# Phase one degree count: one-hot operands built per group of ten tiles in three slots, with a broadcast comparison for the row index

A Trainium2 kernel in raw Bass, reviewed for correctness before it was run.

## The reference

~~~python
import numpy as np
import jax
import jax.numpy as jnp
def _softmax(x, axis=-1):
    return jax.nn.softmax(x, axis=axis)
def _gelu(x):
    return jax.nn.gelu(x, approximate=True)
def _silu(x):
    return jax.nn.silu(x)
def _sigmoid(x):
    return jax.nn.sigmoid(x)
def _layernorm(x, axis=-1, eps=1e-05):
    m = jnp.mean(x, axis=axis, keepdims=True)
    v = jnp.var(x, axis=axis, keepdims=True)
    return (x - m) / jnp.sqrt(v + eps)
def _scatter_add(tgt, idx, src, axis=0):
    return tgt.at[idx].add(src)
def _segment_sum(src, seg, n):
    return jax.ops.segment_sum(src, seg, n)
kernel_name = 'mk_gnn_preln_d2_gnn_r32_a035f3'
def setup_inputs(seed: int=0):
    np.random.seed(seed)
    _w = jnp.asarray
    def _rec_inputs():
        import jax
        import jax.numpy as jnp
        _gk = jax.random.key(seed)
        x = -0.000202 + 1 * jax.random.normal(jax.random.fold_in(_gk, 1), (50000, 128), jnp.float32)
        src = jax.random.randint(jax.random.fold_in(_gk, 2), (50000,), 0, 50000, jnp.int32)
        dst = jax.random.randint(jax.random.fold_in(_gk, 3), (50000,), 0, 50000, jnp.int32)
        _o = jnp.argsort(dst, stable=True)
        src = src[_o]
        dst = dst[_o]
        edge_attr_50 = 0.000164634 + 1.0002 * jax.random.normal(jax.random.fold_in(_gk, 11), (50000, 50), jnp.float32)
        edge_weight = jax.random.uniform(jax.random.fold_in(_gk, 13), (50000,), jnp.float32, 0.0, 0.999999)
        return (x, src, dst, edge_attr_50, edge_weight)
    x, src, dst, edge_attr_50, edge_weight = _rec_inputs()
    def _L0_gnn_setup():
        import jax, jax.numpy as jnp
        import numpy as np
        N_NODES = 50000
        N_EDGES = 50000
        D_FEAT = 128
        key = jax.random.key(seed)
        k1, k2, k3 = jax.random.split(key, 3)
        x = jax.random.normal(k1, (N_NODES, D_FEAT), dtype=jnp.float32)
        edge_index = jax.random.randint(k2, (2, N_EDGES), 0, N_NODES, dtype=jnp.int64)
        edge_attr = jax.random.uniform(k3, (N_EDGES,), dtype=jnp.float32)
        return {'x': x, 'edge_index': edge_index, 'edge_attr': edge_attr}
    _L0_gnn_all = _L0_gnn_setup()
    _L0_gnn_in = {k: v for k, v in _L0_gnn_all.items() if k in ()}
    del _L0_gnn_all
    def _L1_gnn_setup():
        import jax, jax.numpy as jnp
        import numpy as np
        N_NODES = 50000
        N_EDGES = 25000
        NODE_DIM = 128
        EDGE_DIM = 50
        HIDDEN_DIM = 128
        def _linear_params(key, fan_in, fan_out):
            kw, kb = jax.random.split(key)
            bound = 1.0 / np.sqrt(fan_in)
            W = jax.random.uniform(kw, (fan_in, fan_out), minval=-bound, maxval=bound, dtype=jnp.float32)
            b = jax.random.uniform(kb, (fan_out,), minval=-bound, maxval=bound, dtype=jnp.float32)
            return (W, b)
        key = jax.random.key(seed)
        ks = jax.random.split(key, 7)
        x = jax.random.normal(ks[0], (N_NODES, NODE_DIM), dtype=jnp.float32)
        edge_index = jax.random.randint(ks[1], (2, N_EDGES), 0, N_NODES, dtype=jnp.int64)
        edge_features = jax.random.normal(ks[2], (N_EDGES, EDGE_DIM), dtype=jnp.float32)
        We1, be1 = _linear_params(ks[3], EDGE_DIM, HIDDEN_DIM)
        We2, be2 = _linear_params(ks[4], HIDDEN_DIM, NODE_DIM)
        Wn1, bn1 = _linear_params(ks[5], NODE_DIM, HIDDEN_DIM)
        Wn2, bn2 = _linear_params(ks[6], HIDDEN_DIM, NODE_DIM)
        return {'x': x, 'edge_index': edge_index, 'edge_features': edge_features, 'We1': We1, 'be1': be1, 'We2': We2, 'be2': be2, 'Wn1': Wn1, 'bn1': bn1, 'Wn2': Wn2, 'bn2': bn2}
    _L1_gnn_all = _L1_gnn_setup()
    _L1_gnn_in = {k: v for k, v in _L1_gnn_all.items() if k in ('We1', 'be1', 'We2', 'be2', 'Wn1', 'bn1', 'Wn2', 'bn2')}
    del _L1_gnn_all
    return {'x': x, 'src': src, 'dst': dst, 'edge_attr_50': edge_attr_50, 'edge_weight': edge_weight, 'L1_gnn_We1': _L1_gnn_in['We1'], 'L1_gnn_be1': _L1_gnn_in['be1'], 'L1_gnn_We2': _L1_gnn_in['We2'], 'L1_gnn_be2': _L1_gnn_in['be2'], 'L1_gnn_Wn1': _L1_gnn_in['Wn1'], 'L1_gnn_bn1': _L1_gnn_in['bn1'], 'L1_gnn_Wn2': _L1_gnn_in['Wn2'], 'L1_gnn_bn2': _L1_gnn_in['bn2']}
def reference(x, src, dst, edge_attr_50, edge_weight, L1_gnn_We1, L1_gnn_be1, L1_gnn_We2, L1_gnn_be2, L1_gnn_Wn1, L1_gnn_bn1, L1_gnn_Wn2, L1_gnn_bn2):
    import jax
    import jax.numpy as jnp
    def _L0_gnn_ref(x, edge_index, edge_attr):
        import jax, jax.numpy as jnp
        import numpy as np
        N_NODES = 50000
        N_EDGES = 50000
        D_FEAT = 128
        row, col = (edge_index[0], edge_index[1])
        num_nodes = x.shape[0]
        deg = jax.ops.segment_sum(jnp.ones_like(edge_attr), row, num_segments=num_nodes)
        deg_inv_sqrt = jnp.where(deg > 0, deg ** (-0.5), 0.0)
        w = deg_inv_sqrt[row] * edge_attr * deg_inv_sqrt[col]
        w = jnp.where(row == col, 0.0, w)
        agg = jax.ops.segment_sum(w[:, None] * x[col], row, num_segments=num_nodes)
        out = agg + (deg_inv_sqrt * deg_inv_sqrt)[:, None] * x
        return out
    def _L1_gnn_ref(x, edge_index, edge_features, We1, be1, We2, be2, Wn1, bn1, Wn2, bn2):
        import jax, jax.numpy as jnp
        import numpy as np
        N_NODES = 50000
        N_EDGES = 25000
        NODE_DIM = 128
        EDGE_DIM = 50
        HIDDEN_DIM = 128
        def _linear_params(key, fan_in, fan_out):
            kw, kb = jax.random.split(key)
            bound = 1.0 / np.sqrt(fan_in)
            W = jax.random.uniform(kw, (fan_in, fan_out), minval=-bound, maxval=bound, dtype=jnp.float32)
            b = jax.random.uniform(kb, (fan_out,), minval=-bound, maxval=bound, dtype=jnp.float32)
            return (W, b)
        src = edge_index[0]
        dst = edge_index[1]
        edge_weights = jax.nn.silu(edge_features @ We1 + be1) @ We2 + be2
        messages = x[src] * edge_weights
        agg = jax.ops.segment_sum(messages, dst, num_segments=x.shape[0])
        out = jax.nn.silu(agg @ Wn1 + bn1) @ Wn2 + bn2
        return x + out
    edge_index = jnp.stack([src, dst])
    h = jnp.maximum(_layernorm(x, axis=-1), 0.0)
    x = x + _L0_gnn_ref(h, edge_index, edge_weight)
    h = jnp.maximum(_layernorm(x, axis=-1), 0.0)
    x = x + _L1_gnn_ref(h, edge_index, edge_attr_50, L1_gnn_We1, L1_gnn_be1, L1_gnn_We2, L1_gnn_be2, L1_gnn_Wn1, L1_gnn_bn1, L1_gnn_Wn2, L1_gnn_bn2)
    return x
_drawn_inputs = setup_inputs
def setup_inputs(seed=0):
    import zlib
    import numpy as np
    out = dict(_drawn_inputs(seed))
    spreads = {}
    factors = {'edge_attr_50': 5.057,
     'L1_gnn_We1': 5.007,
     'L1_gnn_be1': 8.0,
     'L1_gnn_We2': 4.81,
     'L1_gnn_be2': 28.136,
     'L1_gnn_Wn1': 4.574,
     'L1_gnn_bn1': 59.328,
     'L1_gnn_Wn2': 3.973,
     'L1_gnn_bn2': 64.0}
    for name, (base, spread) in spreads.items():
        noise = np.random.default_rng([zlib.crc32(name.encode()), seed]).standard_normal(out[name].shape)
        drawn = base * np.exp(spread * noise) if base else spread * noise
        out[name] = jnp.asarray(drawn.astype(out[name].dtype))
    for name, factor in factors.items():
        out[name] = (out[name] * factor).astype(out[name].dtype)
    return out
~~~

## The kernel before

This version passed the check below.

Parts that the change does not touch are left out, as marked.

~~~python
import concourse.bass as bass
from concourse import mybir
from contextlib import ExitStack
ALU = mybir.AluOpType
ACT = mybir.ActivationFunctionType
F32 = mybir.dt.float32
F16 = mybir.dt.float16
BF16 = mybir.dt.bfloat16
I32 = mybir.dt.int32
N = 50000
D = 128
DE = 50
P = 128
Q = 32
T = N // P
TAIL = N - P * T
K = 10
NG = T // K
PAIRS = K // 2
RING = 6
AHEAD = 4
ZW = 132
EPS = 1e-5
MAGIC = float(0x5F3759DF)
NEWTON = 3
RSQRT_STEPS = 1 + 4 * NEWTON
assert NG * K == T and NG % 2 == 1 and PAIRS > 2
assert RING % 2 == 0 and NG % 2 == 1 and 2 < NG % RING < RING and AHEAD <= RING - 2
class Steps:
    def __init__(self, sem, waited=None):
        self.eng, self.sem, self.start, self.n, self.waited = None, sem, 0, 0, waited
    def link(self, instruction):
        instruction.then_inc(self.sem, 1)
        self.n += 1
        self.eng.wait_ge(self.sem, self.start + self.n)
        if self.waited:
            self.eng.sem_inc(self.waited, 1)
    def enter(self, i, per_turn):
        self.before = self.start + self.n
        self.start, self.n, self.per_turn = i * per_turn + self.before, 0, per_turn
    def leave(self, turns):
        assert self.n == self.per_turn, (self.n, self.per_turn)
        self.start, self.n = self.before + turns * self.per_turn, 0
def build(nc, x, src, dst, src_by_tile, dst_by_tile, attr_t, edge_weight, we1, be1, we2, be2, wn1, bn1, wn2, bn2, out):
    main = P * T
    with ExitStack() as ctx:
        def sb(name, shape, dt=F32):
            return ctx.enter_context(nc.sbuf_tensor(name, shape, dt))
        def sem(name):
            return ctx.enter_context(nc.semaphore(name))
        g_table = nc.dram_tensor("g_table", (N, D), F32).ap()
        z_table = nc.dram_tensor("z_table", (N + P, ZW), F32).ap()
        m_table = nc.dram_tensor("m_table", (N + P, D), F32).ap()
        def rows(table):
# ... lines 55 to 68 left out
        first_rows = sb("first_rows", [3 * Q, P], BF16)
        steps, pool_steps = Steps(sem("dve_steps")), Steps(sem("pool_steps"), sem("pool_waited"))
        def rsqrt(e, steps, y, v, t):
            steps.link(e.tensor_scalar(y.bitcast(I32), v.bitcast(I32), -0.5, MAGIC, ALU.mult, ALU.add))
            for _ in range(NEWTON):
                steps.link(e.tensor_tensor(t, y, y, ALU.mult))
                steps.link(e.tensor_tensor(t, t, v, ALU.mult))
                steps.link(e.tensor_scalar(t, t, -0.5, 1.5, ALU.mult, ALU.add))
                steps.link(e.tensor_tensor(y, y, t, ALU.mult))
        def layernorm_coefficients(e, steps, n, k, eps_d, dis, st, small, scale, shift):
            total, diff, var, room = (small[0:n, m, 0:k] for m in range(4))
            scale, shift, even, odd = scale[0:n, 0:k], shift[0:n, 0:k], st[0:n, 0:k, 0:3], st[0:n, 0:k, 3:6]
            e.tensor_tensor(total, even[:, :, 1], odd[:, :, 1], ALU.add)
            e.tensor_tensor(var, even[:, :, 2], odd[:, :, 2], ALU.add)
            steps.link(e.tensor_tensor(diff, even[:, :, 1], odd[:, :, 1], ALU.subtract))
            e.tensor_scalar(var, var, 1.0 / D, EPS if eps_d is None else 0.0, ALU.mult, ALU.add)
            e.tensor_scalar(total, total, -0.5, 0.0, ALU.mult, ALU.add)
            steps.link(e.tensor_tensor(diff, diff, diff, ALU.mult))
            steps.link(e.tensor_scalar(diff, diff, 0.25, 0.0, ALU.mult, ALU.add))
            if eps_d is not None:
                steps.link(e.tensor_tensor(var, var, eps_d, ALU.add))
            steps.link(e.tensor_tensor(var, var, diff, ALU.add))
            rsqrt(e, steps, scale, var, room)
            if dis is not None:
                steps.link(e.tensor_tensor(scale, scale, dis, ALU.mult))
            return e.tensor_tensor(shift, total, scale, ALU.mult)
        ln_steps = 5 + RSQRT_STEPS
        with ExitStack() as ph:
            hot_q = ph.enter_context(nc.sbuf_tensor("hot_q", [P, K, P], BF16))
            hot_r = ph.enter_context(nc.sbuf_tensor("hot_r", [P, K, T + 1], BF16))
            iota_q = ph.enter_context(nc.sbuf_tensor("iota_q", [P, P], F16))
            iota_r = ph.enter_context(nc.sbuf_tensor("iota_r", [P, T + 1], F16))
            q = ph.enter_context(nc.sbuf_tensor("q", [P, T + 1], F32))
            r = ph.enter_context(nc.sbuf_tensor("r", [P, T + 1], F32))
            t1 = ph.enter_context(nc.sbuf_tensor("t1", [P, T + 1], F32))
            i1 = ph.enter_context(nc.sbuf_tensor("i1", [P, T + 1], I32))
            rest, term = (ph.enter_context(nc.sbuf_tensor(n, [3 * Q, D], F32)) for n in ("rest", "term"))
            qr = ph.enter_context(nc.sbuf_tensor("qr", [P, 2, K], F32))
            deg = ph.enter_context(nc.psum_tensor("deg", [P, 512], F32))
            edges_in, weights_in = ph.enter_context(nc.semaphore("edges_in")), sem("weights_in")
            pads_set, consts_set = ph.enter_context(nc.semaphore("pads_set")), sem("consts_set")
            rows_set = ph.enter_context(nc.semaphore("rows_set"))
            hots_ready = ph.enter_context(nc.semaphore("hots_ready"))
            hots_used = ph.enter_context(nc.semaphore("hots_used"))
            block = ph.enter_context(nc.Block())
            PADS, CONSTS = 3, 9
            @block.sync
            def _(sp):
                sp.wait_ge(pads_set, PADS)
                for held, edges in ((src_i, src), (dst_i, dst), (ew, edge_weight)):
                    sp.dma_start(held[:, 0:T], edges[0:main].rearrange("(p t) -> p t", t=T)).then_inc(edges_in, 16)
                    sp.dma_start(held[0:TAIL, T:T + 1], edges[main:N].rearrange("(p t) -> p t", t=1)).then_inc(edges_in, 16)
                for held, w in ((w1e, we1), (w2e, we2), (w1n, wn1), (w2n, wn2)):
                    sp.dma_start(held[:, :], w[:, :]).then_inc(weights_in, 16)
                for held, b in ((b1e, be1), (b1n, bn1)):
                    sp.dma_start(held[:, :], b.rearrange("(p t) -> p t", t=1)).then_inc(weights_in, 16)
                for held, b in ((b2e, be2), (b2n, bn2)):
                    sp.dma_start(held[:, :], b.partition_broadcast(3 * Q)).then_inc(weights_in, 16)
                sp.wait_ge(weights_in, 16 * 8)
            @block.gpsimd
            def _(pool):
                for held in (src_i, dst_i, ew):
                    nc.gpsimd.memset(held[:, T:T + 1], 0).then_inc(pads_set, 1)
                nc.gpsimd.iota(iota_q[:, :], [[1, P]], base=0, channel_multiplier=0,
                               allow_small_or_imprecise_dtypes=True).then_inc(consts_set, 1)
                nc.gpsimd.iota(iota_r[:, :], [[1, T + 1]], base=0, channel_multiplier=0,
                               allow_small_or_imprecise_dtypes=True).then_inc(consts_set, 1)
                nc.gpsimd.iota(spare_row[:, :], [[0, 1]], base=N, channel_multiplier=1,
                               allow_small_or_imprecise_dtypes=True).then_inc(consts_set, 1)
                nc.gpsimd.memset(zeros[:, :], 0.0).then_inc(consts_set, 1)
                nc.gpsimd.memset(before[:, :], 1.0).then_inc(consts_set, 1)
                nc.gpsimd.memset(ident[:, :], 0.0).then_inc(consts_set, 1)
                pool.wait_ge(consts_set, 6)
                nc.gpsimd.affine_select(out=ident[:, :], in_=ident[:, :], compare_op=ALU.not_equal, fill=1.0, base=0,
                                        pattern=[[-1, P]], channel_multiplier=1).then_inc(consts_set, 1)
                for at in (0, 2 * P):
                    nc.gpsimd.affine_select(out=before[:, at:at + P], in_=before[:, at:at + P], compare_op=ALU.is_gt,
                                            fill=0.0, base=0, pattern=[[-1, P]],
                                            channel_multiplier=1).then_inc(consts_set, 1)
            @block.vector
            def _(dve):
                steps.eng = dve
                steps.link(nc.vector.memset(first_rows[:, :], 0.0))
                for at in range(0, 3 * Q, Q):
                    nc.vector.memset(first_rows[at:at + 1, :], 1.0).then_inc(rows_set, 1)
                dve.wait_ge(edges_in, 16 * 6)
                nc.vector.tensor_copy(src_f[:, :], src_i[:, :])
                steps.link(nc.vector.tensor_copy(dst_f[:, :], dst_i[:, :]))
                steps.link(nc.vector.tensor_scalar(i1[:, :], src_f[:, :], 1.0 / T, None, ALU.mult))
                steps.link(nc.vector.tensor_copy(q[:, :], i1[:, :]))
                steps.link(nc.vector.scalar_tensor_tensor(out=r[:, :], in0=q[:, :], scalar=-float(T), in1=src_f[:, :],
                                                          op0=ALU.mult, op1=ALU.add))
                for op, bound, sign in ((ALU.is_lt, 0.0, -1.0), (ALU.is_ge, float(T), 1.0)):
                    steps.link(nc.vector.tensor_scalar(t1[:, :], r[:, :], bound, sign, op, ALU.mult))
                    nc.vector.tensor_tensor(q[:, :], q[:, :], t1[:, :], ALU.add)
                    steps.link(nc.vector.scalar_tensor_tensor(out=r[:, :], in0=t1[:, :], scalar=-float(T),
                                                              in1=r[:, :], op0=ALU.mult, op1=ALU.add))
                steps.link(nc.vector.tensor_scalar(t1[:, :], src_f[:, :], float(main), None, ALU.is_ge))
                steps.link(nc.vector.scalar_tensor_tensor(out=d_all[:, :], in0=r[:, :], scalar=-float(P), in1=t1[:, :],
                                                          op0=ALU.add, op1=ALU.mult))
                steps.link(nc.vector.tensor_tensor(q[:, :], q[:, :], d_all[:, :], ALU.add))
                steps.link(nc.vector.scalar_tensor_tensor(out=d_all[:, :], in0=r[:, :], scalar=-float(T), in1=t1[:, :],
                                                          op0=ALU.add, op1=ALU.mult))
                steps.link(nc.vector.tensor_tensor(r[:, :], r[:, :], d_all[:, :], ALU.subtract))
                dve.wait_ge(consts_set, CONSTS)
                def hots(tiles, n, at_q, at_r):
                    for j in tiles:
                        nc.vector.tensor_scalar(hot_q[0:n, j, :], iota_q[0:n, :], at_q[0:n, j:j + 1], None,
                                                ALU.is_equal)
                        last = nc.vector.tensor_scalar(hot_r[0:n, j, :], iota_r[0:n, :], at_r[0:n, j:j + 1],
                                                       None, ALU.is_equal)
                    last.then_inc(hots_ready, 1)
                with dve.Fori(0, NG) as g:
                    steps.enter(g, 2)
                    for half in range(2):
                        dve.wait_ge(hots_used, g * 2 + (half + 1))
                        at, now = slice(half * K // 2, (half + 1) * K // 2), bass.ds(g * K + half * K // 2, K // 2)
                        nc.vector.tensor_copy(qr[:, 0, at], q[:, now])
                        steps.link(nc.vector.tensor_copy(qr[:, 1, at], r[:, now]))
                        hots(range(half * K // 2, (half + 1) * K // 2), P, qr[:, 0, :], qr[:, 1, :])
                steps.leave(NG)
                dve.wait_ge(hots_used, NG * 2 + 1)
                hots([0], TAIL, q[:, T:T + 1], r[:, T:T + 1])
                dve.wait_ge(weights_in, 16 * 8)
                for b2, terms in ((b2e, b2e_terms), (b2n, b2n_terms)):
                    steps.link(nc.vector.tensor_copy(rest[:, :], b2[:, :]))
                    for quadrant in range(3):
                        steps.link(nc.vector.tensor_copy(terms[:, 0:D], rest[:, :]))
                        if quadrant < 2:
                            for at in range(quadrant + 1, 3):
                                later = slice(at * Q, (at + 1) * Q)
                                steps.link(nc.vector.tensor_copy(term[later, :], terms[later, 0:D]))
                                steps.link(nc.vector.tensor_tensor(rest[later, :], rest[later, :], term[later, :],
                                                                   ALU.subtract))
                    nc.vector.tensor_copy(terms[:, D:2 * D], terms[:, 0:D])
                steps.link(nc.vector.tensor_tensor(t1[:, :], src_f[:, :], dst_f[:, :], ALU.not_equal))
                steps.link(nc.vector.tensor_tensor(ew[:, :], ew[:, :], t1[:, :], ALU.mult))
                dve.wait_ge(hots_used, NG * 2 + 3)
                nc.vector.tensor_scalar(t1[:, :], deg[:, 0:T + 1], 1.0, None, ALU.min)
                steps.link(nc.vector.tensor_scalar(d_all[:, :], deg[:, 0:T + 1], 1.0, None, ALU.max))
                rsqrt(nc.vector, steps, r_all[:, :], d_all[:, :], q[:, :])
                nc.vector.tensor_scalar(eps_d_all[:, :], d_all[:, :], EPS, None, ALU.mult)
                nc.vector.tensor_tensor(s_all[:, :], d_all[:, :], r_all[:, :], ALU.mult)
                steps.link(nc.vector.tensor_tensor(dis_all[:, :], t1[:, :], r_all[:, :], ALU.mult))
            @block.tensor
            def _(pe):
                pe.wait_ge(consts_set, CONSTS)
                pe.wait_ge(rows_set, 3)
                nc.tensor.matmul(deg[:, 0:T + 1], first_rows[:, :],
                                 zeros[0:3 * Q, 0:T + 1].bitcast(BF16)[:, 0:T + 1],
                                 start=True, stop=False, skip_group_check=True)
                pe.sem_inc(hots_used, 2)
                def count(tiles, n, last_of_all=False):
                    for j in tiles:
                        last = nc.tensor.matmul(deg[:, 0:T + 1], hot_q[0:n, j, :], hot_r[0:n, j, :],
                                                start=False, stop=last_of_all, skip_group_check=True)
                    last.then_inc(hots_used, 1)
                with pe.Fori(0, NG) as g:
                    for half in range(2):
                        pe.wait_ge(hots_ready, g * 2 + (half + 1))
                        count(range(half * K // 2, (half + 1) * K // 2), P)
                pe.wait_ge(hots_ready, NG * 2 + 1)
                count([0], TAIL, last_of_all=True)
        def pairs(tiles):
            return [range(j, min(j + 2, tiles)) for j in range(0, tiles, 2)]
        def size(g):
            if isinstance(g, int) and g >= NG:
                return (1, TAIL) if g == NG else (0, 0)
            return K, P
        def node_groups(eng, group, steps=None, per_group=0):
            with eng.Fori(0, NG // RING) as i:
                if steps:
                    steps.enter(i, RING * per_group)
                for b in range(RING):
                    group(i * RING + b, i, b, K, P)
            if steps:
                steps.leave(NG // RING)
            for b in range(NG % RING + 1):
                group(NG // RING * RING + b, NG // RING, b, *size(NG // RING * RING + b))
        def node_coefficients(pool, stats_ready, coef_ready, st, coef, small, eps_d, dis):
            pool_steps.eng = pool
            def groups_(g, b, slot, many, tiles, n):
                pool.wait_ge(stats_ready, g + many)
                k = tiles * many
                extra = [a and a[0:n, bass.ds(g * K, k)] for a in (eps_d, dis)]
                layernorm_coefficients(nc.gpsimd, pool_steps, n, k, *extra, st[:, b * K:b * K + k, :],
                                       small[:, slot], coef[:, 0, b * K:b * K + k],
                                       coef[:, 1, b * K:b * K + k]).then_inc(coef_ready, many)
            with pool.Fori(0, NG // RING) as i:
                pool_steps.enter(i, RING // 2 * ln_steps)
                for b in range(0, RING, 2):
                    groups_(i * RING + b, b, b // 2, 2, K, P)
            pool_steps.leave(NG // RING)
            left = NG // RING * RING
            for b in range(0, NG % RING - 1, 2):
                groups_(left + b, b, b // 2, 2, K, P)
            groups_(NG - 1, NG % RING - 1, RING // 2 - 1, 1, K, P)
            groups_(NG, NG % RING, RING // 2, 1, 1, TAIL)
        def node_group_ahead(g, i, b, m):
            to = g + m, i + (b + m) // RING, (b + m) % RING, *size(g + m)
            return to if to[3] else None
        def node_rows(table, g, tiles):
            if tiles == 1:
                return table[main:N, :].rearrange("(t p) d -> p t d", t=1)
            return rows(table)[:, bass.ds(g * K, K), :]
        with ExitStack() as ph:
            def buf(name, shape, dt=F32):
                return ph.enter_context(nc.sbuf_tensor(name, shape, dt))
            def flag(name):
                return ph.enter_context(nc.semaphore(name))
# ... lines 279 to 285 left out
            fill_set = flag("fill_set2")
            block = ph.enter_context(nc.Block())
            @block.sync
            def _(sp):
                for b, (table, at, n) in enumerate(((z_table, N, P // 2), (z_table, N + P // 2, P // 2),
                                                    (m_table, main, TAIL // 2), (m_table, main + TAIL // 2, TAIL // 2))):
                    sp.dma_start(table[at:at + n, :], zeros[0:n, 0:table.shape[1]]).then_inc(stored[b], 16)
                for b in range(4, RING):
                    sp.dma_start(m_table[N + b:N + b + 1, :], zeros[0:1, 0:D]).then_inc(stored[b], 16)
# ... lines 295 to 298 left out
                def group(g, i, b, tiles, n):
# ... lines 300 to 303 left out
                    sp.dma_start(node_rows(z_table[0:N, :], g, tiles), zt[0:n, b, 0:tiles, :]).then_inc(stored[b], 16)
                with sp.Fori(0, NG // RING - 1) as i:
                    for b in range(RING):
                        group(i * RING + b, i, b, K, P)
# ... lines 308 to 312 left out
            def _(dve):
# ... lines 314 to 321 left out
                def group(g, i, b, tiles, n):
                    if to := node_group_ahead(g, i, b, AHEAD):
                        stats(*to)
                    dve.wait_ge(stored[b], i * 32 + 16)
                    nc.vector.tensor_copy(zt[0:n, b, 0:tiles, D], d_all[0:n, bass.ds(g * K, tiles)])
                    steps.link(nc.vector.tensor_copy(s_now[0:n, b, 0:tiles], s_all[0:n, bass.ds(g * K, tiles)]))
                    dve.wait_ge(g_ready, g + 1)
                    for j in range(tiles):
# ... lines 330 to 335 left out
                node_groups(dve, group, steps, 1)
            @block.gpsimd
            def _(pool):
                node_coefficients(pool, stats_ready, coef_ready, st, coef, small, None, dis_all)
            @block.scalar
            def _(act):
                def group(g, i, b, tiles, n):
                    act.wait_ge(coef_ready, g + 1)
                    act.wait_ge(stored[b], i * 32 + 16)
                    for j in range(tiles):
                        at = b * K + j
                        last = nc.scalar.activation(gt[0:n, b, j, :], xt[0:n, b, j, :], ACT.Relu,
                                                    scale=coef[0:n, 0, at:at + 1], bias=coef[0:n, 1, at:at + 1])
                    last.then_inc(g_ready, 1)
                node_groups(act, group)
        def edge_layer(layer):
# ... lines 352 to 355 left out
            with ExitStack() as ph:
                def buf(name, shape, dt=F32):
                    return ph.enter_context(nc.sbuf_tensor(f"{name}_{layer}", shape, dt))
                def bank(name):
                    return ph.enter_context(nc.psum_tensor(f"{name}_{layer}", [P, 2 * P], F32))
                def flag(name):
                    return ph.enter_context(nc.semaphore(f"{name}_{layer}"))
# ... lines 363 to 396 left out
                else:
                    cleared, fill_set = flag("cleared"), flag("fill_set")
                block = ph.enter_context(nc.Block())
                def pairs(tiles):
                    return [range(j, min(j + 2, tiles)) for j in range(0, tiles, 2)]
                def groups(eng, group, per_turn=None):
                    with eng.Fori(0, NG // 2 - 1) as i:
                        if per_turn is not None:
                            steps.enter(i, per_turn)
                        for b in range(2):
                            group(i * 2 + b, i, b, K, P)
                    if per_turn is not None:
                        steps.leave(NG // 2 - 1)
                    for g in range(NG - 3, NG + 1):
                        group(g, g // 2, g % 2, *size(g))
                def size(g):
                    if isinstance(g, int) and g >= NG:
                        return (1, TAIL) if g == NG else (0, 0)
                    return K, P
                def pair_ahead(g, i, b, k, m):
                    g, i, b, k = (g + 1, i + b, 1 - b, k + m - PAIRS) if k + m >= PAIRS else (g, i, b, k + m)
                    tiles, n = size(g)
                    return (g * PAIRS + k, g, i, b, k, pairs(tiles)[k], n) if k < len(pairs(tiles)) else None
                @block.sync
                def _(sp):
                    def group(g, i, b, tiles, n):
                        at = bass.ds(g * (K * P), tiles * n)
                        sp.wait_ge(compared, g * PAIRS + 1)
                        sp.dma_start(spread[:, b, 0:tiles * n],
                                     keys_by_tile[at].partition_broadcast(P)).then_inc(spread_in[b], 16)
                        if mlp:
                            sp.wait_ge(hid_summed, g * PAIRS + 1)
                            sp.dma_start(ea[:, b, 0:tiles * n], attr_t[:, at]).then_inc(ea_in[b], 16)
                        elif tiles == K:
                            sp.dma_start(rows(m_table)[:, bass.ds(g * K, K), :],
                                         zeros[:, :].rearrange("p (k d) -> p k d", d=D)).then_inc(cleared, 16)
                    groups(sp, group)
                    if not mlp:
                        sp.wait_ge(cleared, 16 * NG)
                @block.gpsimd
                def _(pool):
                    pool.sem_inc(added, K - 1)
                    at = N + (P // 2 if mlp else 0)
                    pool.dma_start(m_table[at:at + P // 2, :], zeros[0:P // 2, 0:D]).then_inc(sums_added, 16)
                    def gather(b, j, n):
                        pool.indirect_dma_start(got[0:n, b, j, :], None, table[:, :],
                                                bass.IndirectOffsetOnAxis(gather_at[0:n, b, j:j + 1], axis=0)
                                                ).then_inc(gathered[b], 16)
                    def group(g, i, b, tiles, n):
                        ahead, ahead_n = size(g + 2)
                        for k, pair in enumerate(pairs(tiles)):
                            if k == 0 and ahead:
                                pool.wait_ge(indices_staged, g + 3)
                                if mlp:
                                    pool.wait_ge(normed_ready, g + 1)
                                else:
                                    pool.wait_ge(summed, g * PAIRS + (2 * PAIRS + 1))
                                pool.sem_inc(waited, 1)
                            for j in pair:
                                if j < ahead:
                                    gather(b, j, ahead_n)
                            pool.wait_ge(sums_added, (g * PAIRS + k) * 32 + 16)
                            pool.sem_inc(added, 1)
                            if k == 0:
                                pool.wait_ge(rows_picked, g + 1)
                            pool.wait_ge(sums_ready, g * PAIRS + (k + 3))
                            pool.sem_inc(waited, 1)
                            for j in pair:
                                pool.indirect_dma_start(
                                    sums_table[:, :], bass.IndirectOffsetOnAxis(sums_at[0:n, b, j:j + 1], axis=0),
                                    sums[0:n, b, j, :], None, compute_op=ALU.add).then_inc(sums_added, 16)
                    for g in range(2):
                        pool.wait_ge(indices_staged, g + 1)
# ... lines 470 to 474 left out
                def _(dve):
                    steps.eng = dve
                    dve.sem_inc(compared, PAIRS + 1)
                    if mlp:
                        dve.sem_inc(message_ready, 2)
                    def stage_indices(g, b, tiles, n):
                        nc.vector.tensor_copy(gather_at[0:n, b, 0:tiles],
                                              gather_i[0:n, bass.ds(g * K, tiles)]).then_inc(indices_staged, 1)
                    def stage_keys(g, i, b, tiles, n):
                        cols = bass.ds(g * K, tiles)
                        if not mlp:
                            nc.vector.tensor_copy(weight[0:n, b, 0:tiles], ew[0:n, cols])
# ... lines 487 to 489 left out
                    def compare(g, b, k, tiles, n):
                        dve.wait_ge(compared, g * PAIRS + (k + PAIRS))
                        for m, j in enumerate(pairs(tiles)[k]):
                            others = n if tiles == 1 else (m + 1) * P
                            at = m * P
                            mine, theirs = key[0:n, b, j:j + 1], spread[0:n, b, 2 * k * P:2 * k * P + others]
                            if mlp:
                                nc.vector.tensor_scalar(same[0:n, b, k, at:at + others], theirs, mine, None,
                                                        ALU.is_equal)
                            else:
                                nc.vector.tensor_scalar(same[0:n, b, k, at:at + others], theirs, mine,
                                                        weight[0:n, b, j:j + 1], ALU.is_equal, ALU.mult)
                            last = nc.vector.scalar_tensor_tensor(
                                out=junk[0:n, (b + k) % 2, at:at + others], in0=theirs, scalar=mine,
                                in1=before[0:n, at:at + others], op0=ALU.is_equal, op1=ALU.mult,
                                accum_out=dup[0:n, j:j + 1])
                        last.then_inc(compared, 1)
# ... lines 507 to 514 left out
                    def norm(g, i, b, tiles, n):
                        dve.wait_ge(gathered[b], i * 16 * K + 16 * tiles)
                        nc.vector.tensor_scalar(eps_d[0:n, 0:tiles], got[0:n, b, 0:tiles, D], EPS, None, ALU.mult)
                        for j in range(tiles):
                            last = nc.vector.bn_stats(st[0:n, j, :], got[0:n, b, j, 0:D])
# ... lines 520 to 600 left out
                @block.tensor
                def _(pe):
                    pe.sem_inc(summed, PAIRS + 1)
                    if mlp:
                        pe.sem_inc(hid_summed, PAIRS + 1)
                        pe.sem_inc(filter_ready, 2)
                    def hide(p, g, i, b, k, pair, n):
                        if k == 0:
                            pe.wait_ge(ea_in[b], i * 16 + 16)
                        pe.wait_ge(hid_ready, p + 1)
                        cols = len(pair) * n
                        nc.tensor.matmul(hidden_p[(b + k) % 2][:, 0:cols], w1e[:, :],
                                         ea[:, b, 2 * k * P:2 * k * P + cols],
                                         start=True, stop=True).then_inc(hid_summed, 1)
                    def make_filter(p, g, i, b, k, pair, n):
                        bank_ = filter_p[(b + k) % 2]
                        pe.wait_ge(message_ready, p + 1)
                        nc.tensor.matmul(bank_[0:n, 0:len(pair) * D], first_rows[:, 0:n], b2e_terms[:, 0:len(pair) * D],
                                         start=True, stop=False, skip_group_check=True)
                        pe.wait_ge(hid_ready, p + 3)
                        for m in range(len(pair)):
                            last = nc.tensor.matmul(bank_[0:n, m * D:(m + 1) * D],
# ... lines 623 to 625 left out
                    def group(g, i, b, tiles, n):
                        for k, pair in enumerate(pairs(tiles)):
                            p = g * PAIRS + k
                            if mlp:
                                if to := pair_ahead(g, i, b, k, 2):
                                    hide(*to)
                                if to := pair_ahead(g, i, b, k, 1):
                                    make_filter(*to)
                                pe.wait_ge(message_ready, p + 3)
                                data = [message[0:n, (b + k) % 2, m, :] for m in range(len(pair))]
                            else:
                                if k == 0:
                                    pe.wait_ge(gathered[b], i * 16 * K + 16 * tiles)
                                data = [got[0:n, b, j, :] for j in pair]
                            pe.wait_ge(compared, p + (PAIRS + 2))
                            pe.wait_ge(sums_ready, p + 1)
                            bank_, same_ = pair_sums[(b + k) % 2], same[0:n, b, k, :]
                            last = nc.tensor.matmul(bank_[0:n, 0:D], same_[:, 0:n], data[0],
# ... lines 644 to 656 left out
        with ExitStack() as ph:
            def buf(name, shape, dt=F32):
                return ph.enter_context(nc.sbuf_tensor(name, shape, dt))
            def flag(name):
                return ph.enter_context(nc.semaphore(name))
            def banks(name):
                return [ph.enter_context(nc.psum_tensor(f"{name}{b}", [P, 2 * P], F32)) for b in range(2)]
# ... lines 664 to 782 left out
            @block.tensor
            def _(pe):
                pe.sem_inc(hid_summed, 2)
                pe.sem_inc(branch_summed, 2)
                def turn(p, i, b, k, js, n):
                    if k == 0:
                        pe.wait_ge(rows_in[b], i * 32 + 32)
                    for m, j in enumerate(js):
                        last = nc.tensor.transpose(mt_p[(b + k) % 2][:, m * n:(m + 1) * n], mn[0:n, b, j, :],
                                                   ident[0:n, 0:n])
                    last.then_inc(turned, 1)
                def hide(p, i, b, k, js, n):
                    pe.wait_ge(mt_ready, p + 1)
                    pe.wait_ge(hid_ready, p + 1)
                    nc.tensor.matmul(hidden_p[(b + k) % 2][:, 0:len(js) * n], w1n[:, :],
                                     mt[:, (b + k) % 2, 0:len(js) * n],
                                     start=True, stop=True).then_inc(hid_summed, 1)
                def group(g, i, b, tiles, n):
                    for k, js in enumerate(pairs(tiles)):
# ... lines 802 to 804 left out
                        if to := pair_ahead(g, i, b, k, 1):
                            hide(*to)
                        pe.wait_ge(branch_added, p + 1)
                        nc.tensor.matmul(bank_[0:n, 0:len(js) * D], first_rows[:, 0:n], b2n_terms[:, 0:len(js) * D],
                                         start=True, stop=False, skip_group_check=True)
                        pe.wait_ge(hid_ready, p + 3)
                        for m in range(len(js)):
                            last = nc.tensor.matmul(bank_[0:n, m * D:(m + 1) * D],
# ... lines 813 to 819 left out
INPUTS = ["x", "src", "dst", "src_by_tile", "dst_by_tile", "attr_t", "edge_weight", "L1_gnn_We1", "L1_gnn_be1",
          "L1_gnn_We2", "L1_gnn_be2", "L1_gnn_Wn1", "L1_gnn_bn1", "L1_gnn_Wn2", "L1_gnn_bn2"]
def kernel(**inputs):
# ... lines 823 to 834 left out
    for name in INPUTS:
        a = np.ascontiguousarray(inputs[name])
        arrays[f"in_{name}"] = a
        args.append(nc.dram_tensor(f"in_{name}", a.shape, mybir.dt.from_np(a.dtype), kind="ExternalInput").ap())
    args.append(nc.dram_tensor("out", (N, D), F32, kind="ExternalOutput").ap())
# ... lines 840 to 842 left out
~~~

## The change

The degree histogram multiplies a one-hot of the node's partition index by a one-hot of its column index for every tile of 128 edges. The change builds all ten partition one-hots of a group with one 16-bit `tensor_tensor` comparison, against an iota repeated over `K` and a half-precision copy `q_short` broadcast along the compared axis. The one-hot buffers become three whole-group slots instead of two half-group ones. VectorE can then run up to three groups ahead of TensorE with fewer instructions.

~~~diff
--- before.py
+++ after.py
@@ -23,9 +23,9 @@
 EPS = 1e-5
 MAGIC = float(0x5F3759DF)
 NEWTON = 3
 RSQRT_STEPS = 1 + 4 * NEWTON
-assert NG * K == T and NG % 2 == 1 and PAIRS > 2
+assert NG * K == T and NG % 3 == 0 and NG % 2 == 1 and PAIRS > 2
 assert RING % 2 == 0 and NG % 2 == 1 and 2 < NG % RING < RING and AHEAD <= RING - 2
 class Steps:
     def __init__(self, sem, waited=None):
         self.eng, self.sem, self.start, self.n, self.waited = None, sem, 0, 0, waited
@@ -93,22 +93,24 @@
                 steps.link(e.tensor_tensor(scale, scale, dis, ALU.mult))
             return e.tensor_tensor(shift, total, scale, ALU.mult)
         ln_steps = 5 + RSQRT_STEPS
         with ExitStack() as ph:
-            hot_q = ph.enter_context(nc.sbuf_tensor("hot_q", [P, K, P], BF16))
-            hot_r = ph.enter_context(nc.sbuf_tensor("hot_r", [P, K, T + 1], BF16))
-            iota_q = ph.enter_context(nc.sbuf_tensor("iota_q", [P, P], F16))
+            hot_q = ph.enter_context(nc.sbuf_tensor("hot_q", [P, 3, P, K], BF16))
+            hot_r = ph.enter_context(nc.sbuf_tensor("hot_r", [P, 3, K, T + 1], BF16))
+            iota_q = ph.enter_context(nc.sbuf_tensor("iota_q", [P, P, K], F16))
+            q_short = ph.enter_context(nc.sbuf_tensor("q_short", [P, T + 1], F16))
             iota_r = ph.enter_context(nc.sbuf_tensor("iota_r", [P, T + 1], F16))
             q = ph.enter_context(nc.sbuf_tensor("q", [P, T + 1], F32))
             r = ph.enter_context(nc.sbuf_tensor("r", [P, T + 1], F32))
             t1 = ph.enter_context(nc.sbuf_tensor("t1", [P, T + 1], F32))
             i1 = ph.enter_context(nc.sbuf_tensor("i1", [P, T + 1], I32))
             rest, term = (ph.enter_context(nc.sbuf_tensor(n, [3 * Q, D], F32)) for n in ("rest", "term"))
-            qr = ph.enter_context(nc.sbuf_tensor("qr", [P, 2, K], F32))
+            r_now = ph.enter_context(nc.sbuf_tensor("r_now1", [P, 3, K], F32))
             deg = ph.enter_context(nc.psum_tensor("deg", [P, 512], F32))
             edges_in, weights_in = ph.enter_context(nc.semaphore("edges_in")), sem("weights_in")
             pads_set, consts_set = ph.enter_context(nc.semaphore("pads_set")), sem("consts_set")
             rows_set = ph.enter_context(nc.semaphore("rows_set"))
+            q_ready = ph.enter_context(nc.semaphore("q_ready"))
             hots_ready = ph.enter_context(nc.semaphore("hots_ready"))
             hots_used = ph.enter_context(nc.semaphore("hots_used"))
             block = ph.enter_context(nc.Block())
             PADS, CONSTS = 3, 9
@@ -128,9 +130,9 @@
             @block.gpsimd
             def _(pool):
                 for held in (src_i, dst_i, ew):
                     nc.gpsimd.memset(held[:, T:T + 1], 0).then_inc(pads_set, 1)
-                nc.gpsimd.iota(iota_q[:, :], [[1, P]], base=0, channel_multiplier=0,
+                nc.gpsimd.iota(iota_q[:, :, :], [[1, P], [0, K]], base=0, channel_multiplier=0,
                                allow_small_or_imprecise_dtypes=True).then_inc(consts_set, 1)
                 nc.gpsimd.iota(iota_r[:, :], [[1, T + 1]], base=0, channel_multiplier=0,
                                allow_small_or_imprecise_dtypes=True).then_inc(consts_set, 1)
                 nc.gpsimd.iota(spare_row[:, :], [[0, 1]], base=N, channel_multiplier=1,
@@ -170,26 +172,31 @@
                 steps.link(nc.vector.scalar_tensor_tensor(out=d_all[:, :], in0=r[:, :], scalar=-float(T), in1=t1[:, :],
                                                           op0=ALU.add, op1=ALU.mult))
                 steps.link(nc.vector.tensor_tensor(r[:, :], r[:, :], d_all[:, :], ALU.subtract))
                 dve.wait_ge(consts_set, CONSTS)
-                def hots(tiles, n, at_q, at_r):
-                    for j in tiles:
-                        nc.vector.tensor_scalar(hot_q[0:n, j, :], iota_q[0:n, :], at_q[0:n, j:j + 1], None,
-                                                ALU.is_equal)
-                        last = nc.vector.tensor_scalar(hot_r[0:n, j, :], iota_r[0:n, :], at_r[0:n, j:j + 1],
-                                                       None, ALU.is_equal)
-                    last.then_inc(hots_ready, 1)
-                with dve.Fori(0, NG) as g:
-                    steps.enter(g, 2)
-                    for half in range(2):
-                        dve.wait_ge(hots_used, g * 2 + (half + 1))
-                        at, now = slice(half * K // 2, (half + 1) * K // 2), bass.ds(g * K + half * K // 2, K // 2)
-                        nc.vector.tensor_copy(qr[:, 0, at], q[:, now])
-                        steps.link(nc.vector.tensor_copy(qr[:, 1, at], r[:, now]))
-                        hots(range(half * K // 2, (half + 1) * K // 2), P, qr[:, 0, :], qr[:, 1, :])
-                steps.leave(NG)
-                dve.wait_ge(hots_used, NG * 2 + 1)
-                hots([0], TAIL, q[:, T:T + 1], r[:, T:T + 1])
+                nc.vector.tensor_copy(q_short[:, :], q[:, :]).then_inc(q_ready, 1)
+                dve.wait_ge(q_ready, 1)
+                with dve.Fori(0, NG // 3) as i:
+                    steps.enter(i, 3)
+                    for b in range(3):
+                        g = i * 3 + b
+                        dve.wait_ge(hots_used, g + 1)
+                        nc.vector.tensor_copy(r_now[:, b, :], r[:, bass.ds(g * K, K)]).then_inc(steps.sem, 1)
+                        nc.vector.tensor_tensor(
+                            hot_q[:, b, :, :], iota_q[:, :, :],
+                            q_short[:, bass.ds(g * K, K)].unsqueeze(1).to_broadcast([P, P, K]), ALU.is_equal)
+                        steps.n += 1
+                        dve.wait_ge(steps.sem, steps.start + steps.n)
+                        for j in range(K):
+                            last = nc.vector.tensor_scalar(hot_r[:, b, j, :], iota_r[:, :], r_now[:, b, j:j + 1], None,
+                                                           ALU.is_equal)
+                        last.then_inc(hots_ready, 1)
+                steps.leave(NG // 3)
+                dve.wait_ge(hots_used, NG + 1)
+                nc.vector.tensor_scalar(hot_q[0:TAIL, 0, :, 0], iota_q[0:TAIL, :, 0], q[0:TAIL, T:T + 1], None,
+                                        ALU.is_equal)
+                nc.vector.tensor_scalar(hot_r[0:TAIL, 0, 0, :], iota_r[0:TAIL, :], r[0:TAIL, T:T + 1], None,
+                                        ALU.is_equal).then_inc(hots_ready, 1)
                 dve.wait_ge(weights_in, 16 * 8)
                 for b2, terms in ((b2e, b2e_terms), (b2n, b2n_terms)):
                     steps.link(nc.vector.tensor_copy(rest[:, :], b2[:, :]))
                     for quadrant in range(3):
@@ -202,9 +209,9 @@
                                                                    ALU.subtract))
                     nc.vector.tensor_copy(terms[:, D:2 * D], terms[:, 0:D])
                 steps.link(nc.vector.tensor_tensor(t1[:, :], src_f[:, :], dst_f[:, :], ALU.not_equal))
                 steps.link(nc.vector.tensor_tensor(ew[:, :], ew[:, :], t1[:, :], ALU.mult))
-                dve.wait_ge(hots_used, NG * 2 + 3)
+                dve.wait_ge(hots_used, NG + 4)
                 nc.vector.tensor_scalar(t1[:, :], deg[:, 0:T + 1], 1.0, None, ALU.min)
                 steps.link(nc.vector.tensor_scalar(d_all[:, :], deg[:, 0:T + 1], 1.0, None, ALU.max))
                 rsqrt(nc.vector, steps, r_all[:, :], d_all[:, :], q[:, :])
                 nc.vector.tensor_scalar(eps_d_all[:, :], d_all[:, :], EPS, None, ALU.mult)
@@ -216,20 +223,19 @@
                 pe.wait_ge(rows_set, 3)
                 nc.tensor.matmul(deg[:, 0:T + 1], first_rows[:, :],
                                  zeros[0:3 * Q, 0:T + 1].bitcast(BF16)[:, 0:T + 1],
                                  start=True, stop=False, skip_group_check=True)
-                pe.sem_inc(hots_used, 2)
-                def count(tiles, n, last_of_all=False):
-                    for j in tiles:
-                        last = nc.tensor.matmul(deg[:, 0:T + 1], hot_q[0:n, j, :], hot_r[0:n, j, :],
+                pe.sem_inc(hots_used, 3)
+                def count(g, b, tiles, n, last_of_all=False):
+                    pe.wait_ge(hots_ready, g + 1)
+                    for j in range(tiles):
+                        last = nc.tensor.matmul(deg[:, 0:T + 1], hot_q[0:n, b, :, j], hot_r[0:n, b, j, :],
                                                 start=False, stop=last_of_all, skip_group_check=True)
                     last.then_inc(hots_used, 1)
-                with pe.Fori(0, NG) as g:
-                    for half in range(2):
-                        pe.wait_ge(hots_ready, g * 2 + (half + 1))
-                        count(range(half * K // 2, (half + 1) * K // 2), P)
-                pe.wait_ge(hots_ready, NG * 2 + 1)
-                count([0], TAIL, last_of_all=True)
+                with pe.Fori(0, NG // 3) as i:
+                    for b in range(3):
+                        count(i * 3 + b, b, K, P)
+                count(NG, 0, 1, TAIL, last_of_all=True)
         def pairs(tiles):
             return [range(j, min(j + 2, tiles)) for j in range(0, tiles, 2)]
         def size(g):
             if isinstance(g, int) and g >= NG:
~~~

## The check

The check is the build for the chip, then a run in the instruction-level simulator with its race detector on. The run must end, and the outputs must be finite and agree with the reference within bounds. The ways it can end:

A. it passes
B. a data race: two accesses to the same memory (SBUF, PSUM or DRAM) that nothing orders, a PSUM bank conflict among them
C. a semaphore race: a wait that different increments can meet, or an increment or clear that is not ordered with a wait and can change what the wait sees
D. deadlock or hang: instructions wait on each other for ever, whether the build finds the cycle, the simulator stops, or the run times out
E. NaN or inf turns up in an output or on the way
F. wrong values: finite, but they differ from the reference by more than the check allows
G. a read of memory that was never written or still holds another tile's data, or an access out of bounds
H. the build refuses the kernel: no space, an operand or instruction that the hardware rules do not allow, or a check of the builder such as low-precision accumulation
I. the chip stops the program with an error

## The review, before the run

With N = 50000: T = 390, TAIL = 80, K = 10, NG = 39. `NG % 3 == 0` holds, so both engines make 13 trips of three slots.

**Slot reuse, `hot_q` and `hot_r`.** VectorE writes them and TensorE reads them.
- `pe.sem_inc(hots_used, 3)` opens three slots, and each `count` adds one.
- VectorE waits `hots_used >= g + 1`. For g = 0, 1, 2 the credit suffices. For g = 3 the value 4 needs group 0's last matmul.
- In general the wait proves that group g - 3, the previous user of slot `b`, has finished. All increments come from one in-order engine, so no later group can stand in for an earlier one.
- The slots are disjoint byte ranges, because `b` is the outermost free dimension.

**Tail.** It reuses slot 0, last used by group 36. `count` of group 36 brings the semaphore to 3 + 37 = 40, which equals `NG + 1`. The final wait `NG + 4` = 43 equals 3 + 39 + 1, so `deg` is read only after the tail matmul.

**`hots_ready`.** There is one increment per group on the last `hot_r` comparison, plus one for the tail, 40 in all. TensorE waits `g + 1`, and 40 for the tail. The `hot_q` comparison carries no increment. It precedes the signalling instruction on the same engine, and the earlier version relied on the same order for its unsignalled comparisons.

**`r_now`.**
- The copy increments `steps.sem`, the wide comparison runs, then `dve.wait_ge(steps.sem, steps.start + steps.n)` precedes the scalar reads.
- `steps.n` grows by one per slot. Three per trip matches `steps.enter(i, 3)`, the assertion in `leave` holds, and the total is 39.
- Overwriting slot `b` a trip later is ordered through `hots_ready` and `hots_used`.

**`q_short`.** `q` is final after its linked addition of `d_all`. The copy increments `q_ready`, which is waited for before the loop. All T + 1 columns are written. `q` becomes scratch in `rsqrt` only after the wait for 43, well after the tail comparison has read it.

**Numerics.** Nodes from 49920 upwards are remapped to q = r in 0..79 and r = 390, so q stays in 0..127. Half precision holds those integers exactly, and so does `iota_q`. The results 0 and 1 are exact in bf16 and the counts accumulate in fp32. Columns still use fp32 `r_now` against the F16 iota up to 390, as before.

**Layout.** `iota_q[:, p, k] = p` follows from `[[1, P], [0, K]]`. `hot_q[:, b, p, j]` compares p with `q[:, g*K + j]`, so `hot_q[0:n, b, :, j]` is the [edges, 128] stationary operand for tile j. `hot_r[0:n, b, j, :]` has 391 columns, which fit one PSUM bank. The tail writes exactly `hot_q[0:TAIL, 0, :, 0]` and `hot_r[0:TAIL, 0, 0, :]`, and those are what the last matmul reads.

**PSUM.** The opening `start=True` matmul over `deg` is unchanged, and every later one accumulates. VectorE touches the bank only after TensorE is done.

**Space.** `hot_q` is 7680 B, `hot_r` 23460 B and `iota_q` 2560 B per partition. With the small tables beside them this is far below the roughly 208 KiB that the Trainium skill's SBUF page gives as usable.

**Operand rules.** The stationary operand now has a column step of 10 elements. The skill's TensorE page allows fast weight load for steps from -1023 to 1024, so this is legal. The comparison uses three patterns of at most three dimensions, both inputs start at partition 0, and a zero step is only read. Scalar pointers remain fp32.

**Least trusted place.** `q_short[:, bass.ds(g * K, K)].unsqueeze(1).to_broadcast([P, P, K])` combines a register-held offset with a broadcast middle dimension. The shapes agree: [128, 10] to [128, 1, 10] to [128, 128, 10]. The offset stays within 390 columns, since 38*10 + 10 = 390. Only a builder restriction could object, and nothing shown suggests one.

Chances: A 88%, B 3%, C 1%, D 1%, E 1%, F 2%, G 1%, H 3%, I 0%.

Forecast: A

## The result

The version passed the check.

## Which parts matter

Each of these was run through the same check:

- the change without its part at lines 206 to 231 (from `dve.wait_ge(hots_used, NG * 2 + 3)`) of the kernel before: was refused by the build ("AssertionError: matmul output partition dimension mismatch: expected 1280 (lhsT free dimension), but got 128 /   line 847, in kernel: build(nc, *args) /   line 220, in build: @block.tensor")

## Why

The version passed. The printed code accounts for that at the places below. One part was left out in a separate run; the slips described under the semaphore counts were not run.

**One-hot layout shared by two engines.** VectorE writes `hot_q[:, b, :, :]` as [edge, node partition, tile of the group]. TensorE reads `hot_q[0:n, b, :, j]`, which is 128 elements at a step of `K`. The run without the part at lines 206 to 231, which holds VectorE's final wait as well as TensorE's counting code, shows how tightly the two are tied. The older `hot_q[0:n, j, :]`, applied to the four-dimensional buffer, selects P * K = 1280 elements per edge. The build refused it with "expected 1280 (lhsT free dimension), but got 128". That refusal is about shape and comes before any semaphore acts, so it says nothing about the counts below.

**Slots.** The opening `pe.sem_inc(hots_used, 3)` matches three slots. `dve.wait_ge(hots_used, g + 1)` means that at least g - 2 groups are counted, namely groups 0 to g - 3. Group g - 3 is the last user of slot `b`. A credit of 4 would have let VectorE overwrite a slot that TensorE might still be reading (not run).

**Tail.** Group 36 is the last loop group in slot 0, and its increment brings the value to 3 + 37 = 40, which is `NG + 1`. A wait for `NG` would have proved only group 35 (not run).

**Reading `deg`.** After 39 groups the value is 42, and the tail makes it 43, which is `NG + 4`. A wait for `NG + 3` would be met before the tail matmul finished. VectorE would then read `deg` with nothing ordering it after that write (not run).

**The other direction.** Each group, and the tail, increments `hots_ready` once on its last `hot_r` comparison. `count` waits for `g + 1`, so the tail waits for 40, which is the total. The `hot_q` comparison has no increment and depends on VectorE's program order ahead of the signalling instruction. The earlier version depended on the same order for its unsignalled comparisons, and it also passed.

**`r_now`.** The copy increments `steps.sem`, and the wide comparison is issued before the wait. `steps.n += 1` and `dve.wait_ge(steps.sem, steps.start + steps.n)` then hold back the scalar reads. Three steps per trip agree with `steps.enter(i, 3)` and with the assertion in `leave`.

**`q_short`.** It is copied after the linked addition that makes `q` final, and `q_ready` is waited for before the loop reads it. In `rsqrt`, `q` serves as scratch only after the wait for 43.

**Numbers.** q is at most 127, and F16 holds such integers exactly, so equality with `iota_q` is exact. The column index stays in fp32 as the scalar. The outputs are 0 or 1 in bf16, and the sums are in an F32 PSUM tensor.

The evidence does not separate the `q_short` ordering, the three-slot depth and the tail by runs of their own. It also gives no timing, so whether the change is faster is open.

## On a chip

The simulator pass leaves open how a chip loads a stationary operand with a column step of 10 elements, and what that costs. The Trainium skill's TensorE page puts this step inside its range for fast weight load, but no chip run of this kernel is shown. That the unsignalled `hot_q` writes have landed when the last `hot_r` comparison signals rests on the code's reliance on VectorE order and on the simulator's acceptance of it.

## The review in hindsight

The forecast was right. The deciding step was the count of `hots_used` with real numbers: the wait for `g + 1` proves group g - 3, the tail needs 40, and the final read needs 43. The review also matched `steps.n` with `steps.enter(i, 3)` and followed both layouts to the tail's single tile.

The place it trusted least was the broadcast of `q_short` at a register-held offset. The pass shows that the builder accepts it and that the simulator reads it with the intended meaning.

One step is weaker than it reads. From the range of steps given for fast weight load, the review concluded "so this is legal". That range is a condition for a faster load, not a general rule of legality. The pass supplies what the argument lacked, as far as the build and the simulator go.

## What to carry to other kernels

When a buffer shared by two engines gains a slot dimension or a new order of axes, check every reader's index against the new shape. In this kernel an old index on the new buffer made a 1280-wide operand, which the build refused. When the number of slots or the signals per group change, recount the opening credit, the loop wait, the wait for the leftover tile and the final wait as actual values, because a wait that is one too low is not a shape error.
